# A change to a kernel

A Trainium2 kernel in raw Bass. Each change is traced through the code before it is run; then its result is given, and at the end why.

## The inputs

The reference program's inputs, by name, type and shape:

~~~text
x: float32 [32, 64, 256]
cond_64: float32 [32, 64]
mask_BxS_bf1: bool [32, 64]
L0_cond_g_norm: float32 [256]
L0_cond_Wq: float32 [256, 1024]
L0_cond_Wkv: float32 [256, 128]
L0_cond_q_scale: float32 [64]
L0_cond_k_scale: float32 [64]
L0_cond_null_attn_bias: float32 [16]
L0_cond_w0: float32 [1, 256]
L0_cond_b0: float32 [256]
L0_cond_g0: float32 [256]
L0_cond_w1: float32 [256, 256]
L0_cond_b1: float32 [256]
L0_cond_g1: float32 [256]
L0_cond_w2: float32 [256, 16]
L0_cond_b2: float32 [16]
L0_cond_Wout: float32 [1024, 256]
L0_cond_g_out: float32 [256]
L0_attn_Wq: float32 [256, 256]
L0_attn_Wk: float32 [256, 256]
L0_attn_Wv: float32 [256, 256]
L0_attn_Wo: float32 [256, 256]
L0_attn_decay_logit: float32 []
L0_attn_out_scale: float32 []
L0_cond2_wt: float32 [8, 256]
L0_cond2_wg: float32 [8, 64]
L0_cond2_w_gate: float32 [8, 256, 128]
L0_cond2_w_up: float32 [8, 256, 128]
L0_cond2_w_down: float32 [8, 128, 256]
L0_cond2_sw_gate: float32 [256, 256]
L0_cond2_sw_up: float32 [256, 256]
L0_cond2_sw_down: float32 [256, 256]
L0_ffn_W1: float32 [256, 1024]
L0_ffn_b1: float32 [1024]
L0_ffn_W2: float32 [1024, 256]
L0_ffn_b2: float32 [256]
~~~

## The kernel

This version passes the check below. Parts that the changes do not touch are left out, as marked.

~~~python
import concourse.bass as bass
from concourse import mybir
from contextlib import ExitStack
F32 = mybir.dt.float32
F32R = mybir.dt.float32r
U32 = mybir.dt.uint32
I32 = mybir.dt.int32
U8 = mybir.dt.uint8
ALU = mybir.AluOpType
ACT = mybir.ActivationFunctionType
AX_X = mybir.AxisListType.X
P = 128
B, S, D = (32, 64, 256)
T = B * S
NT = T // P
KD = D // P
H, DH = (16, 64)
HP = H // 2
NK = S + 1
QKV = H * DH + 2 * DH
NB3 = 3
QB = QKV // NB3
QH = QB // DH
PB = QH // 2
E, M = (8, 128)
# ... lines 26 to 31 left out
TG = GT // P
SB = GT // S
BATCHES = ((0, 8), (8, 8))
# ... lines 35 to 44 left out
BANK = 512
LATE = FB + E + B + KD * E
def adaln_attention_ffn(nc, a, out):
    ctx = ExitStack()
    with ctx:
        def sb(name, shape, dt=F32, scope=ctx):
            return scope.enter_context(nc.sbuf_tensor(name, shape, dt))
        xs = sb('xs', [P, NT, D])
        ident = sb('ident', [P, P])
# ... lines 54 to 87 left out
        with ExitStack() as first:
            def s1(name, shape, dt=F32):
                return sb(name, shape, dt, first)
# ... lines 91 to 93 left out
            wout_h = s1('wout_h', [P, HP, D], F32R)
            wout_l = s1('wout_l', [P, HP, D], F32R)
# ... lines 96 to 100 left out
            bias = s1('bias', [P, H, NK])
            biasm = s1('biasm', [P, H, NK])
            mneg = s1('mneg', [P, NT, NK])
            decay = s1('decay', [P, P])
            colsc = s1('colsc', [P, 32])
            half = s1('half', [P, H + 1])
# ... lines 107 to 112 left out
            xn = s1('xn', [P, D])
            xnT_h = s1('xnT_h', [P, KD, P], F32R)
            xnT_l = s1('xnT_l', [P, KD, P], F32R)
            sq = s1('sq', [P, H + 1, DH])
            ss = s1('ss', [P, H + 1])
            sc = s1('sc', [P, H + 1])
            rn = s1('rn', [P, H + 1])
# ... lines 120 to 127 stand in the diff
            mx = s1('mx', [P, H])
            pe = s1('pe', [P, H, NK])
            den = s1('den', [P, H])
            rden = s1('rden', [P, H])
            pr = s1('pr', [P, H * S])
# ... lines 133 to 139 left out
            with ExitStack() as early2:
# ... lines 141 to 146 left out
                w2p = s2('w2p', [P, KD, H])
                relT = s2('relT', [H, 2 * DH])
                goutr = s2('goutr', [P, D])
                nulls = s2('nulls', [P, 2 * DH + H])
                nkB, nullb, nvr = nulls[:, 0:DH], nulls[:, DH:DH + H], nulls[0:2, DH + H:2 * DH + H]
                nksq = s2('nksq', [P, DH])
                mask_u = s2('mask_u', [P, NT, S], U8)
                zeros = s2('zeros', [P, 2, 2, P])
            pT_h = s1('pT_h', [P, HP, P], F32R)
            pT_l = s1('pT_l', [P, HP, P], F32R)
            oT_h = s1('oT_h', [P, HP, P], F32R)
            oT_l = s1('oT_l', [P, HP, P], F32R)
# ... lines 159 to 180 left out
        with ExitStack() as routing:
            lg = sb('lg', [P, NT, E], scope=routing)
            score = sb('score', [P, NT, E], scope=routing)
# ... lines 184 to 215 left out
        bank = [ctx.enter_context(nc.psum_tensor(f'bank{i}', [P, BANK], F32)) for i in range(8)]
        xdram = nc.dram_tensor('slot_x', (ROWS, D), F32, kind='Internal')
        ydram = nc.dram_tensor('slot_y', (SLOTS * P, D), F32, kind='Internal')
        rel_dram = nc.dram_tensor('rel_scratch', (H, S, S), F32, kind='Internal')
        sems = {}
        for n in '''ld_x0 ld_x1 ld_x2 ld_rows ld_qkv ld_q2 ld_out ld_att ld_mlp ld_cols ld_mask ld_late st_rel ld_bias ld_u ld_f st_out
                    pc vc p_const p_tables p_ln    v_zero v_null  v_ln v_hn
                    v_rawqkv v_lower v_fold   v_decay  v_lin
# ... lines 224 to 230 stand in the diff
                    ohs rank_t pos tab st_zero st_x ld_xq0 ld_xq1 ld_xq2 ld_xq3 st_y0 st_y1 ld_g0 ld_g1 ld_g2 ld_g3
                    bx_t bxh bxl bgu_t bg ba bh bht_t bhh bhl bdn_t by
                    gate_t up_t gs lk hw hh hl down_t p ym yv yT_t yT_h yT_l f1_t fr fh fl f2_t obuf'''.split():
            sems[n] = ctx.enter_context(nc.semaphore('s_' + n))
        counted = {}
        def upto(name):
            counted[name] = counted.get(name, 0) + 1
            return counted[name]
        def due(count):
            return max(count, 0) if isinstance(count, int) else count
        def settle(e):
            e.memset(carrier[:, :], 0.0)
        GN, GO, KSC, QSC, DLG, OSC, NKC, NVC, G0, G1, B2C, NSS, NRN, KQS, LNV, LNR, GOS, NKK, NX, MXN, ABX, EXA, LNA, LND, EX1 = (0, 2, 4, 5, 6, 7, 8, 9, 10, 12, 14, 15, 16, 17, 18, 19, 20, 22, 23, 24, 25, 26, 27, 28, 29)
# ... lines 244 to 250 stand in the diff
        SPLIT0 = 0
        def at_step(mapping, i):
            if isinstance(i, int) and i in mapping:
                mapping[i]()
        def pipeline(e, body, after={}):
            def edge(i):
                body(i, i % 2, lambda off: 0 <= i + off < NT, divmod(i - SPLIT0, 2) if i >= SPLIT0 else None)
                at_step(after, i)
# ... lines 259 to 265 left out
        def batch_of(g):
            return [b for b, (t0, n) in enumerate(BATCHES) if t0 <= g * TG < t0 + n][0]
        def batch_bank(b):
            return bank[1 if b % 2 == 0 else 0]
        def x_parts(g, k):
            h, l = (x1A_h, x1A_l) if g < 2 else (x1B_h, x1B_l)
            at_g = slice(g % 2 * GT, (g % 2 + 1) * GT)
# ... lines 273 to 281 left out
        def split_passes(e, dst, stat, mov, start, stop, **kw):
            e.matmul(dst, stat[0], mov[0], start=start, stop=False, **kw)
            e.matmul(dst, stat[0], mov[1], start=False, stop=False, **kw)
# ... lines 285 to 292 left out
        def _(e):
# ... lines 294 to 299 left out
            e.dma_start(colsc[:, 0:B2C + 1], a['cols']).then_inc(sems['ld_cols'], 16)
            e.dma_start(nulls[:, :], a['nulls'].to_broadcast([P, 2 * DH + H])).then_inc(sems['ld_cols'], 16)
            e.dma_start(raw_qkv[:, :, H * DH:QKV], kp('c_Wkv')).then_inc(sems['ld_qkv'], 16)
            e.dma_start(raw_qkv[:, :, 2 * QB:H * DH], kp('c_Wq')[:, :, 2 * QB:H * DH]).then_inc(sems['ld_qkv'], 16)
            e.dma_start(raw_qkv[:, :, 0:2 * QB], kp('c_Wq')[:, :, 0:2 * QB]).then_inc(sems['ld_q2'], 16)
# ... lines 305 to 315 left out
            for b in range(2):
                e.dma_start(bias[b * S:(b + 1) * S, :, 0:S], rel_dram.ap().rearrange('h i j -> i h j')).then_inc(sems['ld_bias'], 16)
# ... lines 318 to 335 left out
            with e.Fori(0, ZPARTS) as x:
                e.wait_ge(sems['unit'], due(x + NS))
                load_unit(gate_e, up_e, down_e, bass.ds(x, 1))
                e.dma_start(zero_v[bass.ds(x, 1), :, :, :].rearrange('c p q d -> p (c q) d'), zrow[:, :].rearrange('p (o d) -> p o d', o=1).to_broadcast([P, ROWS // P // ZPARTS, D])).then_inc(sems['st_zero'], 16)
# ... lines 340 to 374 left out
        def _(e):
            def diagonal(t, pattern, base, cm):
                return e.affine_select(out=t, in_=t, compare_op=ALU.not_equal, fill=1.0, base=base, pattern=pattern, channel_multiplier=cm)
            e.memset(half[:, :], -0.5).then_inc(sems['pc'], 1)
            e.wait_ge(sems['pc'], upto('pc'))
            e.memset(posrow[:, :], 1.0).then_inc(sems['pc'], 1)
            e.wait_ge(sems['pc'], upto('pc'))
            e.iota(posrow[0:1, 0:DH], pattern=[[-1, DH]], base=S - 1, channel_multiplier=0, allow_small_or_imprecise_dtypes=True).then_inc(sems['pc'], 1)
            e.wait_ge(sems['pc'], upto('pc'))
            e.memset(ident[:, :], 0.0).then_inc(sems['pc'], 1)
            e.wait_ge(sems['pc'], upto('pc'))
            diagonal(ident[:, :], [[-1, P]], 0, 1).then_inc(sems['pc'], 1)
            e.wait_ge(sems['pc'], upto('pc'))
            def position_norm(n):
                e.wait_ge(sems['v_ln'], due(n + 1))
                e.tensor_tensor(col(LNR, DH), col(LNV, DH), half[0:DH, 0:1], ALU.pow).then_inc(sems['p_ln'], 1)
                e.wait_ge(sems['p_ln'], upto('p_ln'))
            def constants():
                e.memset(zeros[:, :, :, :], 0.0).then_inc(sems['pc'], 1)
                e.wait_ge(sems['pc'], upto('pc'))
                before = mneg[:, 0:2, 0:S]
                e.memset(before, 1.0).then_inc(sems['pc'], 1)
                e.wait_ge(sems['pc'], upto('pc'))
                e.tensor_copy(ones[:, :].rearrange('p (a b) -> p a b', b=S), before).then_inc(sems['pc'], 1)
                e.wait_ge(sems['pc'], upto('pc'))
                e.affine_select(out=before, in_=before, compare_op=ALU.is_gt, fill=0.0, base=0, pattern=[[S, 2], [1, S]], channel_multiplier=-1).then_inc(sems['pc'], 1)
# ... lines 401 to 408 stand in the diff
                e.wait_ge(sems['pc'], upto('pc'))
            def late_constants():
                e.wait_ge(sems['ld_mask'], 16 * 1)
                e.tensor_scalar(mneg[:, :, 0:S], mask_u[:, :, :], -1.0, BIG, ALU.add, ALU.mult).then_inc(sems['pc'], 1)
                e.wait_ge(sems['pc'], upto('pc'))
                e.memset(zrow[:, :], 0.0).then_inc(sems['pc'], 1)
                e.wait_ge(sems['pc'], upto('pc'))
                e.memset(cg[:, :, :, :], 0.0).then_inc(sems['pc'], 1)
                e.wait_ge(sems['pc'], upto('pc'))
                e.memset(pair_of[:, :], 0.0).then_inc(sems['pc'], 1)
                e.wait_ge(sems['pc'], upto('pc'))
                diagonal(pair_of[:, :].rearrange('p (a b) -> p a b', b=S), [[-1, 2], [0, S]], 0, 1).then_inc(sems['pc'], 1)
                e.wait_ge(sems['pc'], upto('pc'))
                e.iota(iota_j[:, :], pattern=[[1, SLOTS]], base=0, channel_multiplier=0, allow_small_or_imprecise_dtypes=True).then_inc(sems['pc'], 1)
                e.wait_ge(sems['pc'], upto('pc'))
                for n in range(WORD):
                    e.memset(powers[:, :].rearrange('p (w n) -> p w n', n=WORD)[:, :, n:n + 1], float(E ** n)).then_inc(sems['pc'], 1)
                    e.wait_ge(sems['pc'], upto('pc'))
                for b in range(NB):
                    e.memset(rmask[b][:, :, :], 1.0).then_inc(sems['pc'], 1)
                    e.wait_ge(sems['pc'], upto('pc'))
                    e.memset(rmask[b][:, :, 0:1], 0.0).then_inc(sems['pc'], 1)
                    e.wait_ge(sems['pc'], upto('pc'))
                e.iota(decay[:, :], pattern=[[-1, P]], base=-1, channel_multiplier=1, allow_small_or_imprecise_dtypes=True).then_inc(sems['pc'], 1)
                e.wait_ge(sems['pc'], upto('pc'))
                e.iota(iota_e[:, :], pattern=[[1, E]], base=0, channel_multiplier=0, allow_small_or_imprecise_dtypes=True).then_inc(sems['p_const'], 1)
                e.wait_ge(sems['p_const'], upto('p_const'))
            def after_norm0():
                constants()
                position_norm(1)
                e.wait_ge(sems['v_null'], 1)
                e.tensor_tensor(col(NRN), col(NSS), half[:, 0:1], ALU.pow).then_inc(sems['p_tables'], 1)
# ... lines 441 to 453 stand in the diff
            def first_bias():
                e.wait_ge(sems['ld_bias'], 16 * 2)
                mask_bias(0)
            after_keys = {0: first_bias}
            def after_first_scores():
# ... lines 459 to 461 left out
                e.wait_ge(sems['v_rawqkv'], due(NB3))
            def mask_decay():
                e.wait_ge(sems['a_decay'], 3)
                e.affine_select(out=decay[:, :], in_=decay[:, :], compare_op=ALU.is_gt, fill=0.0, base=0, pattern=[[-1, P]], channel_multiplier=1).then_inc(sems['pc'], 1)
                e.wait_ge(sems['pc'], upto('pc'))
                e.memset(decay[S:P, 0:S], 0.0).then_inc(sems['p_tables'], 1)
                e.wait_ge(sems['p_tables'], upto('p_tables'))
            def after_second_scores():
                e.wait_ge(sems['v_lower'], 1)
            def mask_bias(i):
                e.wait_ge(sems['sim'], due(NB3 * i))
                e.tensor_tensor(biasm[:, :, :], bias[:, :, :], (mneg[:, i:i + 1, :] if isinstance(i, int) else mneg[:, bass.ds(i, 1), :]).to_broadcast([P, H, NK]), ALU.add).then_inc(sems['biasm'], 1)
            def split_unit(u):
                e.wait_ge(sems['unit_h'], due(u + 1))
                e.tensor_tensor(at_tile(wu_l, u), stage[:, :], at_tile(wu_h, u).bitcast(F32), ALU.subtract).then_inc(sems['unit'], 1)
# ... lines 477 to 494 stand in the diff
                    e.wait_ge(sems['pT_t'], due(2 * (i - 1)))
                    e.tensor_tensor(pr[:, :].rearrange('p (h k) -> p h k', h=H), pe[:, :, 0:S], rden[:, :].rearrange('p (h o) -> p h o', o=1).to_broadcast([P, H, S]), ALU.mult).then_inc(sems['pr'], 1)
# ... lines 497 to 502 left out
                if live(0):
                    e.wait_ge(sems['mx'], due(i + 1))
                    e.tensor_tensor(sim[:, :, :], sim[:, :, :], mx[:, :].rearrange('p (h o) -> p h o', o=1).to_broadcast([P, H, NK]), ALU.subtract).then_inc(sems['simc'], 1)
# ... lines 506 to 512 stand in the diff
                    e.wait_ge(sems['xn'], due(i + 2))
                    e.tensor_tensor(rs1[:, :], ve1[:, :], half[:, 0:1], ALU.pow).then_inc(sems['ln1_rs'], 1)
# ... lines 515 to 518 left out
            for b, (t0, n) in enumerate(BATCHES):
# ... lines 520 to 539 left out
        def _(e):
# ... lines 541 to 550 left out
            def qkv_upper(c):
                for k in range(KD):
                    last = e.activation(wqkv_h[:, k, c * QB:(c + 1) * QB], raw_qkv[:, k, c * QB:(c + 1) * QB], ACT.Copy, scale=col(GN + k))
# ... lines 554 to 562 left out
            def wout_upper():
                e.wait_ge(sems['ld_out'], 16 * 1)
                e.activation(wout_h[:, :, :], raw_out[:, :, :], ACT.Copy).then_inc(sems['a_wouth'], 1)
                e.wait_ge(sems['a_wouth'], upto('a_wouth'))
            def wvo_upper():
                e.wait_ge(sems['v_fold'], 2 + KD)
                e.activation(wvo_h[:, :, :], wvo_f[:, :, :], ACT.Copy).then_inc(sems['a_tables'], 1)
                e.wait_ge(sems['a_tables'], upto('a_tables'))
            before_squares = {-1: before_first_squares, 0: wvo_upper, NT: lambda: x_upper(1)}
            def decay_exp():
                e.wait_ge(sems['v_decay'], 1)
                e.activation(col(EXA), col(ABX), ACT.Exp, scale=-1.0).then_inc(sems['a_decay'], 1)
                e.wait_ge(sems['a_decay'], upto('a_decay'))
            def decay_log():
                e.wait_ge(sems['v_decay'], 2)
                e.activation(col(LNA), col(EX1), ACT.Ln).then_inc(sems['a_decay'], 1)
                e.wait_ge(sems['a_decay'], upto('a_decay'))
            def decay_power():
                e.wait_ge(sems['v_decay'], 3)
                e.activation(decay[:, :], decay[:, :], ACT.Exp, scale=col(LND)).then_inc(sems['a_decay'], 1)
                e.wait_ge(sems['a_decay'], upto('a_decay'))
            def wt_upper():
                e.wait_ge(sems['ld_late'], 16 * 2)
                e.activation(wt_h[:, :, :], wt_raw[:, :, :], ACT.Copy).then_inc(sems['a_tables'], 1)
# ... lines 587 to 593 stand in the diff
                if live(1):
                    e.wait_ge(sems['xnT'], due(i + 2))
                    e.wait_ge(sems['qkv'], due(NB3 * (i + 1)))
                    e.activation(xnT_h[:, :, :], bank[0][:, 0:D].rearrange('p (k t) -> p k t', k=KD), ACT.Copy).then_inc(sems['xnT_h'], 1)
                if live(-3):
                    e.wait_ge(sems['rt_t'], due(i - 2))
                    e.wait_ge(sems['vo_t'], due(i - 3))
                    e.activation(rT_h[:, :, :], bank[7][:, 0:D].rearrange('p (k t) -> p k t', k=KD), ACT.Copy).then_inc(sems['rT_h'], 1)
                if live(-1):
                    e.wait_ge(sems['av_t'], due(2 * (i - 1)))
                    for c in range(2):
                        e.wait_ge(sems['pT_t'], due(2 * (i - 1) + c + 1))
                        e.activation(pT_h[:, 4 * c:4 * c + 4, :], bank[4 + c][:, :].rearrange('p (b t) -> p b t', b=4), ACT.Copy).then_inc(sems['pT_h'], 1)
                def z_copy():
                    e.wait_ge(sems['znT_t'], due(i - 1))
                    e.wait_ge(sems['sc_t'], due(i - 2))
# ... lines 610 to 616 stand in the diff
                        e.activation(sq[:, QH * c:QH * c + n, :], bank[1 + c][:, 0:n * DH].rearrange('p (h d) -> p h d', d=DH), ACT.Square).then_inc(sems['sq'], 1)
                        if m == 1 and live(-2):
                            z_copy()
                elif live(-2):
                    z_copy()
                if live(-1):
                    e.wait_ge(sems['wo_t'], due(i - 1))
                    for b in range(2):
                        e.wait_ge(sems['av_t'], due(2 * (i - 1) + b + 1))
                        e.activation(oT_h[:, :, b * S:(b + 1) * S], bank[6 + b][:, :].rearrange('p (c t) -> p c t', c=HP), ACT.Identity, bias=col(NVC)).then_inc(sems['oT_h'], 1)
                if live(0):
                    e.wait_ge(sems['simc'], due(i + 1))
                    e.wait_ge(sems['pr'], due(i))
                    e.activation(pe[:, :, :], sim[:, :, :], ACT.Exp).then_inc(sems['pe'], 1)
                if live(1):
                    e.wait_ge(sems['av_t'], due(2 * i))
                    e.wait_ge(sems['qkv'], due(NB3 * (i + 2)))
# ... lines 634 to 639 stand in the diff
                if part is not None and part[1] == 0:
                    u = part[0]
                    e.wait_ge(sems['ld_u'], 48 * (u + 1))
                    e.activation(at_tile(wu_h, u), stage[:, :], ACT.Copy).then_inc(sems['unit_h'], 1)
            def split_dense(c):
                e.wait_ge(sems['ld_f'], 16 * (2 if c < KD else 4))
                dst = w1_h[:, c, :] if c < KD else w2_h[:, (c - KD) * 4:(c - KD) * 4 + 4, :].rearrange('p k n -> p (k n)')
                e.activation(dst, fstage[:, c % 2, :], ACT.Copy).then_inc(sems['f_h'], 1)
            def x_upper(g):
                for k in range(KD):
                    e.wait_ge(sems['x1T_t'], due(KD * g + k + 1))
                    e.activation(x_parts(g, k)[0], bank[2 + k][:, :], ACT.Copy).then_inc(sems['x1T_h'], 1)
            def router_exp(b):
                t0, n = BATCHES[b]
                e.wait_ge(sems['lgs'], due(b + 1))
                e.activation(le[:, t0:t0 + n, :], lg[:, t0:t0 + n, :], ACT.Exp, scale=0.5).then_inc(sems['ra'], 1)
            def first_x():
                e.wait_ge(sems['lg_t'], 1)
                e.activation(cg[:, :, 0, :], bank[1][0:2, 0:NT * E].rearrange('p (t e) -> p t e', e=E), ACT.Copy).then_inc(sems['cg'], 1)
# ... lines 659 to 661 left out
            def unit_gate(n):
                e.wait_ge(sems['gate_t'], due(n + 1))
                e.wait_ge(sems['lk'], due(n))
                e.activation(gs[:, :], gate_bank(n)[:, :], ACT.Copy, scale=0.01).then_inc(sems['gs'], 1)
            def unit_upper(n):
# ... lines 667 to 669 left out
                e.activation(hh[:, n % 2, :], hw[:, n % 2, :], ACT.Copy).then_inc(sems['hh'], 1)
            def shared_out(g):
                e.wait_ge(sems['down_t'], due(NS * (g + 1)))
                for c in range(2):
                    e.activation(p_all[:, g * TG + 2 * c:g * TG + 2 * c + 2, :], bank[2 + c][:, :].rearrange('p (t n) -> p t n', t=2), ACT.Copy).then_inc(sems['p'], 1)
# ... lines 675 to 691 left out
            def slot_x(s):
                e.wait_ge(sems['bx_t'], due(s + 1))
                e.wait_ge(sems['bgu_t'], due(s - 1))
                e.activation(bxT_h[:, s % 2, :, :, :].rearrange('p t k m -> p (t k m)'), bank[s % 2][:, :], ACT.Copy).then_inc(sems['bxh'], 1)
            def slot_leak(s):
                e.wait_ge(sems['bgu_t'], due(s + 1))
                e.wait_ge(sems['ba'], due(s))
                e.activation(bg[:, :, :], bank[2 + s % 2][:, :].rearrange('p (t h m) -> p t h m', t=2, h=2)[:, :, 0, :], ACT.Copy, scale=0.01).then_inc(sems['bg'], 1)
            def slot_h(s):
                e.wait_ge(sems['bht_t'], due(s + 1))
                e.wait_ge(sems['bdn_t'], due(s - 1))
                e.activation(bhT_h[:, s % 2, :, :], bank[4 + s % 2][:, 0:2 * P].rearrange('p (t m) -> p t m', t=2), ACT.Copy).then_inc(sems['bhh'], 1)
            def slot_y(s):
                e.wait_ge(sems['bdn_t'], due(s + 1))
                e.wait_ge(sems[f'st_y{s % 2}'], 16 * (s // 2))
                e.activation(yb[:, s % 2, :, :], bank[6 + s % 2][:, :].rearrange('p (t n) -> p t n', t=2), ACT.Copy).then_inc(sems['by'], 1)
            e.activation(b2hl[:, :], b2r[:, :], ACT.Copy).then_inc(sems['b2_h'], 1)
# ... lines 709 to 726 left out
            def y_upper(g):
                for k in range(KD):
                    e.wait_ge(sems['yT_t'], due(KD * g + k + 1))
                    e.wait_ge(sems['f1_t'], due(FB * g))
                    e.activation(yT_h[:, k, :], bank[k][:, :], ACT.Copy).then_inc(sems['yT_h'], 1)
# ... lines 732 to 746 left out
        def _(e):
            e.wait_ge(sems['pc'], 5)
# ... lines 749 to 768 left out
            def after_first_stats():
                e.wait_ge(sems['ld_cols'], 16 * 2)
                e.tensor_scalar(col(KQS), col(KSC), col(QSC), 8.0, ALU.mult, ALU.mult).then_inc(sems['vc'], 1)
                e.wait_ge(sems['vc'], upto('vc'))
                e.tensor_scalar(col(NX), col(DLG), -1.0, None, ALU.mult).then_inc(sems['vc'], 1)
                e.wait_ge(sems['vc'], upto('vc'))
                e.tensor_tensor(col(ABX), col(NX), col(DLG), ALU.max).then_inc(sems['v_decay'], 1)
                e.wait_ge(sems['v_decay'], upto('v_decay'))
                position_scale(0)
            def after_first_xn():
# ... lines 779 to 782 left out
                e.tensor_scalar(nvhl[:, :], nvhl[:, :].bitcast(F32), ident[0:2, 0:1], None, ALU.mult).then_inc(sems['vc'], 1)
                e.wait_ge(sems['vc'], upto('vc'))
                e.scalar_tensor_tensor(nvhl[:, :], nvf[:, :], ident[0:2, 1:2], nvhl[:, :].bitcast(F32), ALU.mult, ALU.add).then_inc(sems['vc'], 1)
# ... lines 786 to 788 left out
                e.reduce_sum(col(NSS), nksq[:, :], AX_X).then_inc(sems['vc'], 1)
                e.wait_ge(sems['vc'], upto('vc'))
                e.tensor_scalar(col(NSS), col(NSS), 1e-24, None, ALU.max).then_inc(sems['v_null'], 1)
                e.wait_ge(sems['v_null'], upto('v_null'))
                e.wait_ge(sems['pc'], 6)
# ... lines 794 to 803 left out
            def bias_table():
                e.wait_ge(sems['t_mlp'], 3)
                e.tensor_scalar(relT[:, 0:DH], bank[7][0:H, 0:DH], col(B2C, H), None, ALU.add).then_inc(sems['v_lin'], 1)
                e.wait_ge(sems['v_lin'], upto('v_lin'))
                e.wait_ge(sems['p_tables'], 1)
                e.tensor_scalar(col(NKK), col(NKC), col(NRN), col(KQS), ALU.mult, ALU.mult).then_inc(sems['v_null'], 1)
                e.wait_ge(sems['v_null'], upto('v_null'))
            before_second_sums = {-1: bias_table}
            def fold_qk():
# ... lines 813 to 816 left out
                for k in range(KD):
                    e.scalar_tensor_tensor(mqk[:, k, :], bank[7][:, k * D:(k + 1) * D], col(GO + k), goutr[:, :], ALU.mult, ALU.mult).then_inc(sems['v_fold'], 1)
                    e.wait_ge(sems['v_fold'], upto('v_fold'))
            def decay_rate():
# ... lines 821 to 823 left out
                e.tensor_scalar(col(MXN), col(NX), 0.0, None, ALU.max).then_inc(sems['vc'], 1)
                e.wait_ge(sems['vc'], upto('vc'))
                e.wait_ge(sems['a_decay'], 2)
                e.tensor_tensor(col(LND), col(LNA), col(MXN), ALU.add).then_inc(sems['vc'], 1)
                e.wait_ge(sems['vc'], upto('vc'))
                e.tensor_scalar(col(LND), col(LND), -1.0, None, ALU.mult).then_inc(sems['v_decay'], 1)
# ... lines 830 to 834 left out
            def decay_sum():
                e.wait_ge(sems['a_decay'], 1)
                e.tensor_scalar(col(EX1), col(EXA), 1.0, None, ALU.add).then_inc(sems['v_decay'], 1)
                e.wait_ge(sems['v_decay'], upto('v_decay'))
            def decay_ready():
                e.wait_ge(sems['p_tables'], 3)
            before_retrieval = {0: lambda: [fold_vo(), wout_lower()], 3: decay_ready}
            def fold_vo():
                for k in range(KD):
                    e.tensor_tensor(col(GOS + k), col(GO + k), col(OSC), ALU.mult).then_inc(sems['vc'], 1)
                    e.wait_ge(sems['vc'], upto('vc'))
                e.wait_ge(sems['t_fold'], 3)
                e.tensor_scalar(wvo_f[:, 0, :], bank[6][:, 0:D], col(GOS), None, ALU.mult).then_inc(sems['vc'], 1)
                e.wait_ge(sems['vc'], upto('vc'))
                e.tensor_scalar(wvo_f[:, 1, :], bank[6][:, D:2 * D], col(GOS + 1), None, ALU.mult).then_inc(sems['v_fold'], 1)
# ... lines 850 to 861 left out
            def layer_norm_stats(src, n, t, m, ve_ready, ve, rs_taken):
# ... lines 863 to 865 left out
                e.bn_aggr(mv[:, n, :], st6[:, n, :]).then_inc(sems[m], 1)
                e.wait_ge(sems[m], due(2 * t + 2))
# ... lines 868 to 877 stand in the diff
                    e.tensor_scalar(xn[:, :], at_tile(xs, i + 1), mv[:, 0, 0:1], rs1[:, 0:1], ALU.subtract, ALU.mult).then_inc(sems['xn'], 1)
                at_step(after_xn, i)
                if live(0):
                    e.wait_ge(sems['v_h'], due(i + 1))
                    for b, r in ((0, 0), (0, 1), (1, 0), (1, 1)):
                        at_b = (slice(r * DH, (r + 1) * DH), par, b, slice(r * DH, (r + 1) * DH))
                        last = e.tensor_tensor(vblk_l[at_b], bank[NB3][b * S:(b + 1) * S, QB - DH:QB], vblk_h[at_b].bitcast(F32), ALU.subtract)
                    last.then_inc(sems['vblk'], 1)
# ... lines 886 to 891 left out
                at_step(before_retrieval, i)
                if live(-3):
                    e.wait_ge(sems['sc_t'], due(i - 2))
                    e.wait_ge(sems['rt_t'], due(i - 3))
                    e.scalar_tensor_tensor(at[:, :], bank[7][:, 0:P], D ** (-0.5), decay[:, :], ALU.mult, ALU.mult).then_inc(sems['at'], 1)
# ... lines 897 to 906 stand in the diff
                    e.tensor_scalar(zn[:, par, :], bank[6][:, 0:D], mv[:, 1, 0:1], rs2[:, 0:1], ALU.subtract, ALU.mult).then_inc(sems['zn'], 1)
                if live(0):
                    e.wait_ge(sems['sim'], due(NB3 * (i + 1)))
                    e.reduce_max(mx[:, :], sim[:, :, :], AX_X).then_inc(sems['mx'], 1)
                at_step(before_lower, i)
# ... lines 912 to 914 left out
                if live(-1):
                    for c in range(2):
                        e.wait_ge(sems['pT_h'], due(2 * (i - 1) + c + 1))
# ... lines 918 to 927 stand in the diff
                    sums(0)
                if live(2):
                    if isinstance(i, int):
                        e.wait_ge(sems['ld_x0' if i + 2 < 2 else 'ld_x1' if i + 2 < 4 else 'ld_x2'], 16 * 1)
                    e.wait_ge(sems['xn'], due(i + 2))
                    layer_norm_stats(at_tile(xs, i + 2), 0, i + 2, 'mv1', 'ln1_ve', ve1, 'ln1_rs')
# ... lines 934 to 939 stand in the diff
                        e.scalar_tensor_tensor(oT_l[:, :, b * S:(b + 1) * S], bank[6 + b][:, :].rearrange('p (c t) -> p c t', c=HP), col(NVC), oT_h[:, :, b * S:(b + 1) * S].bitcast(F32), ALU.add, ALU.subtract).then_inc(sems['oT_l'], 1)
                if live(0):
                    e.wait_ge(sems['pe'], due(i + 1))
                    e.reduce_sum(den[:, :], pe[:, :, :], AX_X).then_inc(sems['den'], 1)
                    e.wait_ge(sems['den'], due(i + 1))
                    e.wait_ge(sems['pr'], due(i))
                    e.reciprocal(rden[:, :], den[:, :]).then_inc(sems['rden'], 1)
                if live(-3):
                    e.wait_ge(sems['vo_t'], due(i - 2))
# ... lines 949 to 963 stand in the diff
                pick = lambda w1, w2: w1[:, c, :] if c < KD else w2[:, (c - KD) * 4:(c - KD) * 4 + 4, :].rearrange('p k n -> p (k n)')
                e.tensor_tensor(pick(w1_l, w2_l), fstage[:, c % 2, :], pick(w1_h, w2_h).bitcast(F32), ALU.subtract).then_inc(sems['f_l'], 1)
# ... lines 966 to 972 left out
            def over_experts(t, n):
                return t.rearrange('p (t o) -> p t o', o=1).to_broadcast([P, n, E])
            def rlink(ins):
                ins.then_inc(sems['vc'], 1)
                e.wait_ge(sems['vc'], upto('vc'))
            def router_logits(b):
                t0, n = BATCHES[b]
                ts = slice(t0, t0 + n)
# ... lines 981 to 984 left out
            def router_top(b):
                t0, n = BATCHES[b]
                ts = slice(t0, t0 + n)
# ... lines 988 to 990 left out
                rlink(e.tensor_tensor(score[:, ts, :], le[:, ts, :], over_experts(lrec[:, ts], n), ALU.mult))
                settle(e)
                for t in range(t0, t0 + n):
                    last = e.max(top[:, t, :], score[:, t, :])
# ... lines 995 to 1005 left out
                e.tensor_tensor_scan(cs[b][:, :, :].rearrange(flat), rmask[b][:, :, :].rearrange(flat), ohs[b][:, :, :].bitcast(F32).rearrange(flat), 0.0, ALU.mult, ALU.add).then_inc(sems['ohs'], 1)
# ... lines 1007 to 1123 left out
            def mix_second(g, t):
                i = g * TG + t
                e.wait_ge(sems['ym'], due(i + 1))
                e.scalar_tensor_tensor(yg[:, g % 2, 0, t, :], yg[:, g % 2, 1, t, :], topw[:, i, 1:2], yg[:, g % 2, 0, t, :], ALU.mult, ALU.add).then_inc(sems['yv'], 1)
# ... lines 1128 to 1135 left out
            for g in range(G):
# ... lines 1137 to 1145 left out
                for c in range(2):
                    i = g * TG + 2 * c
                    e.wait_ge(sems['f2_c'], due(2 * g + c + 1))
                    e.tensor_tensor(p_all[:, i:i + 2, :], bank[6 + c][:, :].rearrange('p (t n) -> p t n', t=2), xs[:, i:i + 2, :], ALU.add).then_inc(sems['obuf'], 1)
        @block.tensor
        def _(e):
            e.wait_ge(sems['pc'], 5)
# ... lines 1153 to 1173 left out
            after_xnT = {-1: first_hidden}
            def first_banks(m):
                if m == 0:
                    e.wait_ge(sems['pc'], 8)
# ... lines 1178 to 1183 left out
            def after_first_projection():
# ... lines 1185 to 1199 left out
                e.wait_ge(sems['p_tables'], 2)
# ... lines 1201 to 1204 left out
            def body(i, par, live, part):
                if live(-2):
                    e.wait_ge(sems['oT_h'], due(2 * (i - 1)))
                    e.wait_ge(sems['oT_l'], due(2 * (i - 1) - 1))
                    for c in range(HP):
                        upper_passes(e, bank[6][:, 0:D], (wout_h[:, c, :], wout_l[:, c, :]), oT_h[:, c, :], c == 0)
                    e.wait_ge(sems['oT_l'], due(2 * (i - 1)))
                    for c in range(HP):
                        last = e.matmul(bank[6][:, 0:D], oT_l[:, c, :], wout_h[:, c, :], start=False, stop=c == HP - 1)
                    last.then_inc(sems['wo_t'], 1)
                if live(0):
                    e.wait_ge(sems['kn2'], due(i + 1))
                    e.wait_ge(sems['znT'], due(i - 2))
                    e.transpose(bank[0][:, 0:P], kn2[:, :, :].rearrange('p a d -> p (a d)'), ident[:, :]).then_inc(sems['kT_t'], 1)
                    e.wait_ge(sems['x1'], due(i - 3))
                    e.wait_ge(sems['uT'], due(i - 2))
                    for c in (1, 0):
                        e.wait_ge(sems['qn'], due(NB3 * i + (NB3, 2)[c]))
                        for j in range(4):
# ... lines 1224 to 1252 stand in the diff
                        last = e.matmul(bank[7][:, k * P:(k + 1) * P], zn[:, 1 - par, k * P:(k + 1) * P], at[:, :], start=True, stop=True)
                    last.then_inc(sems['rt_t'], 1)
                at_step(while_retrieving, i)
                if live(-1):
                    e.wait_ge(sems['pr'], due(i))
                    e.wait_ge(sems['qT'], due(2 * (i + 1) if live(0) else 2 * NT))
                    e.wait_ge(sems['xnT_l'], due(i + 2 if live(1) else NT))
                    for c in range(2):
                        for j in range(4):
                            h = 8 * c + 2 * j
                            last = e.transpose(bank[4 + c][:, j * P:(j + 1) * P], pr[:, h * S:(h + 2) * S], ident[:, :])
                        last.then_inc(sems['pT_t'], 1)
                def z_transpose():
                    e.wait_ge(sems['zn'], due(i - 1))
                    e.wait_ge(sems['xnT_l'], due(i + 2 if live(1) else NT))
                    for k in range(KD):
                        last = e.transpose(bank[0][:, k * P:(k + 1) * P], zn[:, par, k * P:(k + 1) * P], ident[:, :])
                    last.then_inc(sems['znT_t'], 1)
                if live(1):
                    e.wait_ge(sems['xnT_l'], due(i + 2))
                    for m, c in enumerate(BANKS3):
                        e.wait_ge(sems['sim'], due(NB3 * i + m + 1))
                        at_step(before_bank[m], i)
                        for k in range(KD):
                            last = split_passes(e, bank[1 + c][:, 0:QB], (xnT_h[:, k, :], xnT_l[:, k, :]), (wqkv_h[:, k, c * QB:(c + 1) * QB], wqkv_l[:, k, c * QB:(c + 1) * QB]), k == 0, k == KD - 1)
                        if c == NB3 - 1:
                            last = e.matmul(bank[NB3][:, QB - DH:QB], ones[0:2, :], nvhl[:, :], start=False, stop=True, skip_group_check=True)
# ... lines 1280 to 1282 left out
                at_step(before_values, i)
                if live(-2) and (not live(1)):
                    z_transpose()
                if live(-1):
                    e.wait_ge(sems['pT_l'], due(2 * i))
                    e.wait_ge(sems['vblk'], due(i))
# ... lines 1289 to 1312 left out
            def logits(g):
# ... lines 1314 to 1316 left out
                lo = (g * TG - BATCHES[b][0]) * 2 * E
                e.matmul(batch_bank(b)[:, lo:lo + TG * 2 * E], pair_of[:, :], cg[:, g * TG:(g + 1) * TG, :, :], start=True, stop=False, skip_group_check=True)
                for t in range(TG):
                    dst = batch_bank(b)[:, lo + t * 2 * E:lo + (t + 1) * 2 * E]
# ... lines 1321 to 1325 left out
            def ranks(b):
                n = BATCHES[b][1]
                e.wait_ge(sems['ohs'], due(b + 1))
                dst = batch_bank(b)[:, BANK // 2:BANK // 2 + n * E].rearrange('p (e t) -> p e t', t=n)
# ... lines 1330 to 1332 left out
                e.matmul(dst, ones[:, :], cs[b][:, :, 0:n], start=False, stop=True, skip_group_check=True).then_inc(sems['rank_t'], 1)
# ... lines 1334 to 1348 left out
            def down(n):
# ... lines 1350 to 1353 left out
                for t in range(TG):
                    dst = bank[2 + t // 2][:, t % 2 * D:(t % 2 + 1) * D]
# ... lines 1356 to 1360 left out
                e.wait_ge(sems['sim'], due(NB3 * NT))
# ... lines 1362 to 1413 left out
            def slot_gate_up(s):
                e.wait_ge(sems['bxl'], due(s + 1))
                e.wait_ge(sems['bh'], due(s - 1))
                for t in range(2):
                    u = slot_unit(2 * s + t)
                    dst = bank[2 + s % 2][:, t * D:(t + 1) * D]
# ... lines 1420 to 1458 left out
            def y_transpose(g):
                e.wait_ge(sems['yT_l'], due(KD * g))
                for t in range(TG):
                    e.wait_ge(sems['yv'], due(TG * g + t + 1))
                    for k in range(KD):
                        ins = e.transpose(bank[k][:, t * P:(t + 1) * P], yg[:, g % 2, 0, t, k * P:(k + 1) * P], ident[:, :])
# ... lines 1465 to 1543 left out
~~~

## The check

Each version is built for the chip and then run in the instruction-level simulator with its race detector on. The run must end, and the outputs must be finite and agree with the reference within bounds. A version can fail by a data race, a semaphore race, a deadlock, NaN or inf, wrong values, a read of memory that it has not written, or a refusal by the build. The simulator fills memory that was never written with NaN and refuses most reads of bytes that still belong to an earlier tile. The race detector takes semaphore waits and drains, with what follows from them, as order. Queue order serves between TensorE's matmuls and transposes, except in the row-tile case below; on another engine it does not order a compute instruction's write after an earlier compute instruction's read, whatever the distance. It also counts as data races, when nothing orders them, two engines on one PSUM bank and 32-partition quadrant, reads included; two matmuls from different row tiles of one tiling mode into one bank and quadrant; and two Pool instructions in which different Q7 cores both read or both write the same 16 partitions, the cores being counted from each operand's start partition. A wait on an engine's compute instruction covers its earlier compute instructions. Most reads of SBUF or PSUM bytes last written under another tensor's name are refused, padding included.

## Change 1, to the kernel above

~~~diff
--- before.py
+++ after.py
@@ -120,8 +120,7 @@
             qn = s1('qn', [P, H, DH])
             kn2 = s1('kn2', [P, 2, DH])
             qT = s1('qT', [P, HP, P])
-            kT = s1('kT', [P, P])
-            kblk = s1('kblk', [P, 2, 2 * NK])
+            kh = s1('kh', [P, 2, NK])
             vblk_h = s1('vblk_h', [P, 2, 2, P], F32R)
             vblk_l = s1('vblk_l', [P, 2, 2, P], F32R)
             sim = s1('sim', [P, H, NK])
@@ -224,7 +223,7 @@
                     a_sil a_qkvh a_wouth  a_decay   a_tables
                     t_hT t_mlp t_fold    unit_h unit
                     mv1 ln1_ve ln1_rs xn xnT xnT_h xnT_l qkv sq ss ss_c rn qn kn2 v_h
-                    kT_t kT kblk vblk qT_t qT sim_t biasm sim mx simc pe den rden pr
+                    kT_t kh vblk qT_t qT sim_t biasm sim mx simc pe den rden pr
                     pT_t pT_h pT_l av_t oT_h oT_l wo_t mv2 ln2_ve ln2_rs zn
                     znT_t znT uT_t uT sc_t at rt_t rT_h rT_l vo_t x1
                     f_h f_l b2_h b2_hl x1T_t x1T_h x1T_l f2_c cg lg_t lgs ra
@@ -244,7 +243,15 @@
         def col(c, n=P):
             return colsc[0:n, c:c + 1]
         BANKS3 = tuple(reversed(range(NB3)))
-        NORM_PARTS = ((2 * QH, H + 1), (0, 2 * QH))
+        NORM_PARTS = ((2 * QH, H + 1), (QH, 2 * QH), (0, QH))
+        LAST_PAIR = HP - 1
+        def score_place(r, c):
+            return (bank[3], r * NK) if c == LAST_PAIR else (bank[2 - r], c * NK)
+        def score_part(t, m):
+            return t[:, 2 * LAST_PAIR:H, :] if m == 0 else t[:, m - 1:2 * LAST_PAIR:2, :]
+        def score_bank(m):
+            n = (2, LAST_PAIR, LAST_PAIR)[m]
+            return bank[3 - m][:, 0:n * NK].rearrange('p (h k) -> p h k', k=NK)
         FIRST_I, LAST_I = (-2, NT + 2)
         STEADY0, STEADY1 = (4, NT - 3)
         PAIRS = (STEADY1 - STEADY0 + 1) // 2
@@ -401,8 +408,6 @@
                 e.wait_ge(sems['pc'], upto('pc'))
                 e.tensor_copy(strict[:, :].rearrange('p (a b) -> p a b', b=S), before).then_inc(sems['pc'], 1)
                 e.wait_ge(sems['pc'], upto('pc'))
-                e.memset(kblk[:, :, :], 0.0).then_inc(sems['pc'], 1)
-                e.wait_ge(sems['pc'], upto('pc'))
                 e.memset(relT[:, :], -BIG).then_inc(sems['pc'], 1)
                 e.wait_ge(sems['pc'], upto('pc'))
                 e.memset(mneg[:, :, S:NK], 0.0).then_inc(sems['pc'], 1)
@@ -441,13 +446,10 @@
                 e.wait_ge(sems['p_tables'], upto('p_tables'))
                 late_constants()
             def after_first_projection():
-                e.wait_ge(sems['rn'], 2)
+                e.wait_ge(sems['rn'], NB3)
                 e.wait_ge(sems['ln1_rs'], 2)
                 e.wait_ge(sems['v_null'], 2)
-                for r in range(2):
-                    for b in range(2):
-                        last = e.tensor_copy(kblk[r * DH:(r + 1) * DH, b, r * NK + S:r * NK + S + 1], colsc[r * DH:(r + 1) * DH, NKK:NKK + 1])
-                last.then_inc(sems['p_tables'], 1)
+                e.tensor_copy(kh[:, :, S], colsc[:, NKK:NKK + 1].to_broadcast([P, 2])).then_inc(sems['p_tables'], 1)
                 e.wait_ge(sems['p_tables'], upto('p_tables'))
                 e.tensor_copy(bias[:, :, S:NK], nullb.rearrange('p (h o) -> p h o', o=1)).then_inc(sems['pc'], 1)
                 e.wait_ge(sems['pc'], upto('pc'))
@@ -477,18 +479,11 @@
             position_norm(0)
             def body(i, par, live, part):
                 if live(0):
-                    e.wait_ge(sems['kT'], due(i + 1))
-                    e.wait_ge(sems['sim_t'], due(NB3 * i))
-                    e.wait_ge(sems['rn'], due(2 * (i + 1)))
+                    e.wait_ge(sems['rn'], due(NB3 * (i + 1)))
                     e.wait_ge(sems['ln1_rs'], due(i + 2 if live(1) else NT))
                     if not (isinstance(i, int) and i == 0):
                         e.wait_ge(sems['biasm'], due(i + 1))
                     e.wait_ge(sems['pr'], due(i - 1))
-                    for r in range(2):
-                        head = slice(r * DH, (r + 1) * DH)
-                        last = e.tensor_tensor(kblk[head, :, r * NK:r * NK + S], kT[head, :].rearrange('p (b s) -> p b s', b=2), colsc[head, KQS:KQS + 1].rearrange('p (o s) -> p o s', o=1).to_broadcast([DH, 2, S]), ALU.mult)
-                    last.then_inc(sems['kblk'], 1)
-                    e.wait_ge(sems['kblk'], due(i + 1))
                 at_step(after_keys, i)
                 if live(-1):
                     e.wait_ge(sems['rden'], due(i))
@@ -506,7 +501,7 @@
                 if live(1):
                     e.wait_ge(sems['qn'], due(NB3 * (i + 1)))
                     for n, (lo, hi) in enumerate(NORM_PARTS):
-                        e.wait_ge(sems['ss_c'], due(2 * (i + 1) + n + 1))
+                        e.wait_ge(sems['ss_c'], due(NB3 * (i + 1) + n + 1))
                         e.tensor_tensor(rn[:, lo:hi], sc[:, lo:hi], half[:, lo:hi], ALU.pow).then_inc(sems['rn'], 1)
                 if live(2):
                     e.wait_ge(sems['ln1_ve'], due(i + 3))
@@ -587,7 +582,8 @@
                 e.wait_ge(sems['a_tables'], upto('a_tables'))
             def body(i, par, live, part):
                 if live(0):
-                    e.wait_ge(sems['sim_t'], due(NB3 * i))
+                    e.wait_ge(sems['kT_t'], due(i + 1))
+                    e.activation(kh[:, :, 0:S], bank[0][:, 0:P].rearrange('p (b s) -> p b s', b=2), ACT.Copy, scale=col(KQS)).then_inc(sems['kh'], 1)
                     for n, c in enumerate((1, 0)):
                         e.wait_ge(sems['qT_t'], due(2 * i + n + 1))
                         e.activation(qT[:, 4 * c:4 * c + 4, :], bank[4 + c][:, :].rearrange('p (b t) -> p b t', b=4), ACT.Copy).then_inc(sems['qT'], 1)
@@ -610,7 +606,7 @@
                     e.activation(znT[:, :, :], bank[0][:, 0:D].rearrange('p (k t) -> p k t', k=KD), ACT.Copy).then_inc(sems['znT'], 1)
                 at_step(before_squares, i)
                 if live(1):
-                    e.wait_ge(sems['ss'], due(2 * (i + 1)))
+                    e.wait_ge(sems['ss'], due(NB3 * (i + 1)))
                     for m, c in enumerate(BANKS3):
                         e.wait_ge(sems['qkv'], due(NB3 * (i + 1) + m + 1))
                         n = min(QH, H + 1 - QH * c)
@@ -634,6 +630,9 @@
                     for b, r in ((0, 0), (0, 1), (1, 0), (1, 1)):
                         last = e.activation(vblk_h[r * DH:(r + 1) * DH, 1 - par, b, r * DH:(r + 1) * DH], bank[NB3][b * S:(b + 1) * S, QB - DH:QB], ACT.Copy)
                     last.then_inc(sems['v_h'], 1)
+                    e.wait_ge(sems['rn'], due(NB3 * (i + 1) + 1))
+                    e.wait_ge(sems['kT_t'], due(i + 1))
+                    e.activation(kn2[:, :, :], bank[NB3][:, QB - 2 * DH:QB - DH].rearrange('p (o d) -> p o d', o=1).to_broadcast([P, 2, DH]), ACT.Copy, scale=rn[:, H:H + 1]).then_inc(sems['kn2'], 1)
                 if live(-2):
                     e.wait_ge(sems['uT_t'], due(i - 1))
                     e.activation(uT[:, :, :], bank[5][:, 0:D].rearrange('p (k t) -> p k t', k=KD), ACT.Copy).then_inc(sems['uT'], 1)
@@ -868,10 +867,6 @@
                 e.wait_ge(sems[rs_taken], due(t))
                 e.tensor_scalar(ve[:, :], mv[:, n, 1:2], EPS, None, ALU.add).then_inc(sems[ve_ready], 1)
             def body(i, par, live, part):
-                if live(0):
-                    e.wait_ge(sems['kT_t'], due(i + 1))
-                    e.wait_ge(sems['kblk'], due(i))
-                    e.tensor_copy(kT[:, :], bank[0][:, 0:P]).then_inc(sems['kT'], 1)
                 if live(1):
                     e.wait_ge(sems['ln1_rs'], due(i + 2))
                     e.wait_ge(sems['xnT'], due(i + 1))
@@ -897,10 +892,9 @@
                 if live(0):
                     e.wait_ge(sems['biasm'], due(i + 1))
                     e.wait_ge(sems['pe'], due(i))
-                    for m, c in enumerate(BANKS3):
-                        n = min(QH, H - QH * c)
+                    for m in range(NB3):
                         e.wait_ge(sems['sim_t'], due(NB3 * i + m + 1))
-                        e.tensor_tensor(sim[:, QH * c:QH * c + n, :], bank[1 + c][:, 0:n * NK].rearrange('p (h k) -> p h k', k=NK), biasm[:, QH * c:QH * c + n, :], ALU.add).then_inc(sems['sim'], 1)
+                        e.tensor_tensor(score_part(sim, m), score_bank(m), score_part(biasm, m), ALU.add).then_inc(sems['sim'], 1)
                 if live(-2):
                     e.wait_ge(sems['ln2_rs'], due(i - 1))
                     e.wait_ge(sems['rt_t'], due(i - 3))
@@ -918,10 +912,10 @@
                         e.tensor_tensor(pT_l[:, 4 * c:4 * c + 4, :], bank[4 + c][:, :].rearrange('p (b t) -> p b t', b=4), pT_h[:, 4 * c:4 * c + 4, :].bitcast(F32), ALU.subtract).then_inc(sems['pT_l'], 1)
                 def sums(n):
                     lo, hi = NORM_PARTS[n]
-                    e.wait_ge(sems['sq'], due(NB3 * (i + 1) + (1, NB3)[n]))
+                    e.wait_ge(sems['sq'], due(NB3 * (i + 1) + n + 1))
                     e.reduce_sum(ss[:, lo:hi], sq[:, lo:hi, :], AX_X).then_inc(sems['ss'], 1)
-                    e.wait_ge(sems['ss'], due(2 * (i + 1) + n + 1))
-                    e.wait_ge(sems['rn'], due(2 * (i + 1)))
+                    e.wait_ge(sems['ss'], due(NB3 * (i + 1) + n + 1))
+                    e.wait_ge(sems['rn'], due(NB3 * (i + 1)))
                     e.tensor_scalar(sc[:, lo:hi], ss[:, lo:hi], 1e-24, None, ALU.max).then_inc(sems['ss_c'], 1)
                 at_step(before_sums, i)
                 if live(1):
@@ -934,6 +928,7 @@
                 at_step(before_second_sums, i)
                 if live(1):
                     sums(1)
+                    sums(2)
                 if live(-1):
                     for b in range(2):
                         e.wait_ge(sems['oT_h'], due(2 * (i - 1) + b + 1))
@@ -949,15 +944,11 @@
                     e.tensor_tensor(at_tile(xs, i - 3), bank[4][:, 0:D], at_tile(xs, i - 3), ALU.add).then_inc(sems['x1'], 1)
                 at_step(before_norms, i)
                 if live(1):
-                    e.wait_ge(sems['rn'], due(2 * (i + 1) + 1))
-                    e.wait_ge(sems['kT_t'], due(i + 1))
-                    e.wait_ge(sems['v_h'], due(i + 2))
-                    e.tensor_scalar(kn2[:, :, :], bank[NB3][:, QB - 2 * DH:QB - DH].rearrange('p (o d) -> p o d', o=1).to_broadcast([P, 2, DH]), rn[:, H:H + 1], None, ALU.mult).then_inc(sems['kn2'], 1)
+                    e.wait_ge(sems['kn2'], due(i + 2))
                     e.wait_ge(sems['qT_t'], due(2 * (i + 1)))
-                    for c in BANKS3:
+                    for m, c in enumerate(BANKS3):
                         n = min(QH, H - QH * c)
-                        if c < NB3 - 1:
-                            e.wait_ge(sems['rn'], due(2 * (i + 2)))
+                        e.wait_ge(sems['rn'], due(NB3 * (i + 1) + m + 1))
                         e.tensor_tensor(qn[:, QH * c:QH * c + n, :], bank[1 + c][:, 0:n * DH].rearrange('p (h d) -> p h d', d=DH), rn[:, QH * c:QH * c + n].rearrange('p (h o) -> p h o', o=1).to_broadcast([P, n, DH]), ALU.mult).then_inc(sems['qn'], 1)
             def split_dense(c):
                 e.wait_ge(sems['f_h'], due(c + 1))
@@ -1224,29 +1215,47 @@
                             h = 8 * c + 2 * j
                             last = e.transpose(bank[4 + c][:, j * P:(j + 1) * P], qn[:, h:h + 2, :].rearrange('p h d -> p (h d)'), ident[:, :])
                         last.then_inc(sems['qT_t'], 1)
-                if live(1):
-                    e.wait_ge(sems['xn'], due(i + 2))
-                    e.wait_ge(sems['kT'], due(i + 1))
-                    for k in range(KD):
-                        last = e.transpose(bank[0][:, k * P:(k + 1) * P], xn[:, k * P:(k + 1) * P], ident[:, :])
-                    last.then_inc(sems['xnT'], 1)
-                at_step(after_xnT, i)
                 if live(-3):
                     e.wait_ge(sems['uT'], due(i - 2))
                     e.wait_ge(sems['oT_l'], due(2 * (i - 1) if live(-2) else 2 * NT))
                     for k in range(KD):
                         last = e.matmul(bank[7][:, 0:P], znT[:, k, :], uT[:, k, :], start=k == 0, stop=k == KD - 1)
                     last.then_inc(sems['sc_t'], 1)
+                def score(r, c):
+                    dst, lo = score_place(r, c)
+                    head = slice(r * DH, (r + 1) * DH)
+                    for b in range(2):
+                        last = e.matmul(dst[b * S:(b + 1) * S, lo:lo + NK], qT[head, c, b * S:(b + 1) * S], kh[head, b, :], start=True, stop=True)
+                    return last
+                def xn_transpose(k):
+                    if live(1):
+                        e.wait_ge(sems['xn'], due(i + 2))
+                        e.wait_ge(sems['kh'], due(i + 1))
+                        ins = e.transpose(bank[0][:, k * P:(k + 1) * P], xn[:, k * P:(k + 1) * P], ident[:, :])
+                        if k == KD - 1:
+                            ins.then_inc(sems['xnT'], 1)
                 if live(0):
-                    e.wait_ge(sems['kblk'], due(i + 1))
+                    e.wait_ge(sems['kh'], due(i + 1))
                     e.wait_ge(sems['vblk'], due(i + 1))
-                    for c in reversed(range(HP)):
-                        if c % 4 == 3:
-                            e.wait_ge(sems['qT'], due(2 * i + (1 if c > 4 else 2)))
-                        for b in range(2):
-                            last = e.matmul(bank[1 + c // PB][b * S:(b + 1) * S, c % PB * 2 * NK:(c % PB + 1) * 2 * NK], qT[:, c, b * S:(b + 1) * S], kblk[:, b, :], start=True, stop=True)
-                        if c % PB == 0:
-                            last.then_inc(sems['sim_t'], 1)
+                    e.wait_ge(sems['qT'], due(2 * i + 1))
+                xn_transpose(0)
+                if live(0):
+                    score(0, LAST_PAIR)
+                    score(1, LAST_PAIR - 1)
+                    score(0, LAST_PAIR - 1)
+                    score(1, LAST_PAIR).then_inc(sems['sim_t'], 1)
+                    for c in (5, 4):
+                        for r in range(2):
+                            score(r, c)
+                    e.wait_ge(sems['qT'], due(2 * i + 2))
+                xn_transpose(1)
+                at_step(after_xnT, i)
+                if live(0):
+                    for c in (3, 2, 1, 0):
+                        for r in range(2):
+                            last = score(r, c)
+                            if c == 0:
+                                last.then_inc(sems['sim_t'], 1)
                 if live(-3):
                     e.wait_ge(sems['at'], due(i - 2))
                     for k in range(KD):
~~~

### Trace

1. Hunks in order.
- `kT`, `kblk` are replaced by `kh` [P,2,NK]; semaphores `kT`, `kblk` by `kh`.
- `NORM_PARTS` has three parts; `score_place`, `score_part`, `score_bank` are new (banks 1 to 3, `LAST_PAIR` = 7).
- Pool: the `kblk` memset goes; the null key is copied to `kh[:, :, S]`; the key scaling goes with its waits `kT`, `sim_t`, `kblk`; `rn`, `ss_c` count 3 per tile.
- ScalarE: writes `kh[:, :, 0:S]` from bank 0, loses the `sim_t` wait, counts `ss` by 3, writes `kn2` from bank 3.
- VectorE: the `kT` copy goes; `sim` is written through the new layout; three `sums`; the `kn2` write and `v_h` wait give way to a `kn2` wait.
- TensorE: score matmuls contract over 64 partitions per head; the `xn` transposes move among them.

2. Layout. NK = 65, QH = 6. `score(r, c)` is head 2c+r, since `qn[:, h:h + 2, :]` transposes the even head to partitions 0-63 and the odd one to 64-127. For c = 7 the place is bank 3, columns 0:65 (r=0) and 65:130 (r=1); `score_bank(0)` reads 0:130 into heads 14, 15. For c < 7 it is bank 2 (r=0) or bank 1 (r=1), up to column 455 of 512. m=1 reads bank 2 into heads 0:14:2, m=2 bank 1 into heads 1:14:2. Heads and columns agree. Each matmul has `start=True, stop=True` and nothing accumulates, so cleared bits do no harm.

3. Counts. `sim_t` is raised by `score(1, 7)`, `score(0, 0)`, `score(1, 0)`: 3i+1, 3i+2, 3i+3, that is 1-3 at i=0, 16-18 at i=5, 46-48 at i=15. These are the last writers of banks 3, 2, 1, matching the wait `NB3 * i + m + 1`. `ss`, `ss_c`, `rn` each rise three times per tile; part n (columns 12:17, 6:12, 0:6) matches `sq` bank c = 2, 1, 0. At i=-1 the `qn` loop waits `rn` 1, 2, 3 and `after_first_projection` waits 3. No wait asks for more than is raised.

4. Who writes `kh` before its first read? ScalarE writes columns 0:64 on 128 partitions, and TensorE waits `e.wait_ge(sems['kh'], due(i + 1))`. Pool writes column 64, then raises `p_tables` to 2; TensorE's `after_first_projection` holds `e.wait_ge(sems['p_tables'], 2)`. All 65 columns are written, so the removed memset leaves no hole. `kn2` carries the key twice, so both partition halves of bank 0 hold it.

5. ScalarE no longer waits `sim_t`. Can `kh` or `qT` of trip i be overwritten while trip i-1's scores read them? The `kh` write waits `kT_t` ≥ i+1, raised by a transpose in TensorE's trip i, later in that queue than every score matmul of trip i-1; a wait on an engine's compute instruction covers its earlier compute instructions. The `qT` copies wait `qT_t` ≥ 2i+n+1 from the same trip. Closed by those two waits.

6. Bank 0. ScalarE reads columns 0:128 for `kh`; `xn_transpose(0)` overwrites them after `kh` ≥ i+1, which is the read's own completion. At i=-1 the wait is 0 and no key read exists. `xnT` rises on k=1 and covers k=0.

7. Bank 3 readers. ScalarE now reads it for `kn2`, after its `v_h` copies; VectorE's `qn` read for c=2 is also in bank 3. `e.wait_ge(sems['kn2'], due(i + 2))` comes first and covers the earlier `v_h` copies, replacing the removed wait. TensorE's score writes follow waits on `qn` (3i+3), `vblk` and `kn2`. The scale `rn[:, H:H + 1]` is guarded by `rn` ≥ 3(i+1)+1; its next Pool write waits `qn` ≥ 3(i+2), downstream of `kn2`. A cycle? `rn` part 0 needs `ss_c`, which needs `sq`, issued earlier on ScalarE; Pool's earlier wait on `mx` is met before `sums(0)` on VectorE. The waits resolve.

8. Pool's removed waits. `mask_bias` keeps `e.wait_ge(sems['sim'], due(NB3 * i))`, and `rn`, `ln1_rs`, `biasm`, `pr` waits stay. The dropped ones served `kT` and `kblk`, which no longer exist.

9. Row tiles. The old matmul took `qT[:, c, ...]` over 128 partitions: one row tile. The new operands are `qT[head, ...]`, `kh[head, b, :]`, with `head` 0:64 or 64:128. The Trainium skill, "TensorE: Matmul & The Clock Gate", states that the row position comes from the operands' start partition and that matmuls in different row groups run concurrently. So r=0 and r=1 are different row tiles of one 64-row mode. For c < 7 they go to different banks, 2 and 1, which is legal.

10. Do two row tiles meet in one bank? The sequence at i=0:
- `score(0, 7)`: row tile 0, bank 3, partitions 0:64 then 64:128, columns 0:65.
- `score(1, 6)`: row tile 64, bank 1.
- `score(0, 6)`: row tile 0, bank 2.
- `score(1, 7)`: row tile 64, bank 3, partitions 0:64 then 64:128, columns 65:130.

The first and last write bank 3 on all four quadrants from different row tiles. Disjoint columns do not help: the Trainium skill, "PSUM — Partial Sum Buffer", states that different row tiles may not use one bank at once and that software must synchronise them.

11. Is anything between them an order? No `wait_ge` or drain is printed between `score(0, LAST_PAIR)` and `score(1, LAST_PAIR)`, and the first raises no semaphore. The waits on `kh`, `vblk`, `qT`, `xn` all precede the first. The four matmuls in between give distance, but `score(1, 6)` is in row tile 64 and `score(0, 6)` in row tile 0, the same two tiles in the same mode. The first and the last are in different row tiles of one mode and write one bank and quadrant, where the check grants no queue order, whatever matmuls stand in between. The pair is unordered, and the check names such a pair a data race.

12. Remaining. The half-height writes follow the full-height projection matmuls into banks 1 to 3 through the `qn` wait, itself downstream of `qkv`. The next projection waits `sim` ≥ 3i+m+1 for bank 3-m. Operands are legal: both score inputs start on the same partition, outputs at 0 or 64, ScalarE reads PSUM with per-partition scales in SBUF. SBUF use shrinks. The placement of `after_xnT` at i=-1 still follows both transposes; its body is left out.

13. Weighing. Layout, counts, initialisation and cross-engine orders close. One fault stands: the two row tiles writing bank 3 for the last head pair with no wait between them. It arises on every schedule at i=0, the first scores. The one doubt is whether the interposed matmuls count as separation; the stated rule gives no credit for them. The forecast is a data race on bank 3.

Verdict before the run: it fails with a data race (chance of passing: 27 in 100).

### Result

The version failed with a data race.

~~~text
PsumBankConflict: PSUM bank conflict (core 0): PE WRITE(bank3) and the earlier PE WRITE(bank3) both use PSUM bank 3, partitions 0-31, and nothing orders them: the earlier instruction is PE instruction #54 and engine PE is only synchronized with PE instructions through #48. PSUM collision: two Tensor Engine matmuls from different row tiles (stationary operands at SBUF partitions 0 and 64, tiling mode 64x64) write the same PSUM bank quadrant (partitions 0-63 and 0-63) without ordering. The PE array runs different row tiles of one tiling mode concurrently; on trn2 this is NRT error 1004 (PSUM_COLLISION) at 4 or more fp32 columns per matmul and silently wrong sums at 1-2 columns.
Prior Instruction I-3999 :  PE Matmult out=[dt.float32@bank3_set:[[512, 64], [1, 65]]] in=[dt.float32@kh_set:[[130, 64], [1, 65]], dt.float32@qT_set+896:[[1024, 64], [1, 64]]] start_tensor_calc=True stop_tensor_calc=True tile_size=(64, 64) tile_position=(0, 0) 
Current Instruction I-4005 :  PE Matmult out=[dt.float32@bank3_set+65:[[512, 64], [1, 65]]] in=[dt.float32@kh_set+8320:[[130, 64], [1, 65]], dt.float32@qT_set+66432:[[1024, 64], [1, 64]]] start_tensor_calc=True stop_tensor_calc=True tile_size=(64, 64) tile_position=(64, 0) 
~~~

## Trying a fix

Steps 10 and 11 found this fault. Instruction I-3999 is the last matmul of `score(0, LAST_PAIR)`, row tile 0, and I-4005 opens `score(1, LAST_PAIR)`, row tile 64, at `bank3_set+65`. The repair tried here makes the second wait for the first's completion; two 520-column halves do not fit 512-column banks.

~~~diff
--- before.py
+++ after.py
@@ -224,5 +224,5 @@
                     t_hT t_mlp t_fold    unit_h unit
                     mv1 ln1_ve ln1_rs xn xnT xnT_h xnT_l qkv sq ss ss_c rn qn kn2 v_h
-                    kT_t kh vblk qT_t qT sim_t biasm sim mx simc pe den rden pr
+                    kT_t kh vblk qT_t qT pair_t sim_t biasm sim mx simc pe den rden pr
                     pT_t pT_h pT_l av_t oT_h oT_l wo_t mv2 ln2_ve ln2_rs zn
                     znT_t znT uT_t uT sc_t at rt_t rT_h rT_l vo_t x1
@@ -1241,7 +1241,8 @@
                 xn_transpose(0)
                 if live(0):
-                    score(0, LAST_PAIR)
+                    score(0, LAST_PAIR).then_inc(sems['pair_t'], 1)
                     score(1, LAST_PAIR - 1)
                     score(0, LAST_PAIR - 1)
+                    e.wait_ge(sems['pair_t'], due(i + 1))
                     score(1, LAST_PAIR).then_inc(sems['sim_t'], 1)
                     for c in (5, 4):
~~~

`pair_t` rises once per tile, on the last matmul of `score(0, LAST_PAIR)`, so the wait for i+1 covers both of its writes before row tile 64 enters bank 3. The raise stands earlier in the same queue, so no cycle arises. The semaphore total returns to that of the passing kernel. Pairs 0 to 6 keep one row tile per bank. The remaining risk is a fault hidden later, such as a lost order through the removed `kT` or `kblk` waits. Chance of passing: 82 in 100.

The patched version passed the check.

The run confirms that ordering the two row tiles suffices for the check; the patched version was not run on a chip. The patch cures the fault. The cause calls I-3999 "the last matmul of `score(0, LAST_PAIR)`"; offset 0 in `kh_set` and `bank3_set` makes it the first, b=0. The raise on b=1 covers both. No second place shows.

## Why change 1 failed

The message and the Trainium skill, "PSUM — Partial Sum Buffer", agree on the rule: software must order different row tiles of one tiling mode that write one bank and quadrant. The original kernel was safe because `qT[:, c, ...]` against the zero-padded `kblk` spanned 128 partitions, one row tile.

On a chip an overlap at 65 columns would raise error 1004. Whether the interposed matmuls keep the two writes apart in time was not run.

The trace in hindsight. Steps 10 and 11 decided it, and they hold, but for one detail: step 11 puts all the waits on `kh`, `vblk`, `qT` and `xn` before the first head, while the `qT` wait for 2i+2 and the waits of `xn_transpose(1)` come after `score(1, LAST_PAIR)`. None stands between the two heads, so the conclusion is unchanged. The result settles the doubt in step 13: the checker gives interposed matmuls no credit as separation. The message names no trip. Step 4 rested on left-out call sites of both `after_first_projection` functions, and step 12 noted the left-out body behind `after_xnT`. The trace named no second fault, and the patched version, which passed, keeps the lines closed in steps 2 to 8.

To carry over. When a change narrows a matmul's contraction to a partition slice, list the bank and quadrants that each row tile writes. Any two row tiles of one tiling mode that share a bank and a quadrant need an order between their matmuls that rests on a semaphore wait or a drain; disjoint columns and interposed matmuls do not order them.
